# A change to a kernel

A Trainium2 kernel in raw Bass. Each change is traced through the code before it is run; then its result is given, and at the end why.

## The inputs

From the reference program:

~~~python
kernel_name = 'mk_gnn_preln_d1_gnn_r8_573406'
_drawn_inputs = setup_inputs
def setup_inputs(seed: int=0):
    np.random.seed(seed)
    _w = jnp.asarray
    def _rec_inputs():
        import jax
        import jax.numpy as jnp
        _gk = jax.random.key(seed)
        x = -0.000202 + 1 * jax.random.normal(jax.random.fold_in(_gk, 1), (6250, 128), jnp.float32)
        src = jax.random.randint(jax.random.fold_in(_gk, 2), (200000,), 0, 6250, jnp.int32)
        dst = jnp.minimum((6250 * jax.random.uniform(jax.random.fold_in(_gk, 3), (200000,)) ** 2.0).astype(jnp.int32), 49999)
        _o = jnp.argsort(dst, stable=True)
        src = src[_o]
        dst = dst[_o]
        edge_attr_128 = -5.16925e-05 + 1.00005 * jax.random.normal(jax.random.fold_in(_gk, 12), (200000, 128), jnp.float32)
        return (x, src, dst, edge_attr_128)
    x, src, dst, edge_attr_128 = _rec_inputs()
    def _L0_gnn_setup():
        import jax, jax.numpy as jnp
        import numpy as np
        C = 128
        N_NODES = 6250
        N_EDGES = 100000
        BN_EPS = 1e-05
        def batchnorm(h, w, b):
            mu = jnp.mean(h, axis=0)
            var = jnp.mean((h - mu) ** 2, axis=0)
            return (h - mu) * jax.lax.rsqrt(var + BN_EPS) * w + b
        key = jax.random.key(seed)
        ks = jax.random.split(key, 10)
        lim1 = 1.0 / np.sqrt(2 * C)
        lim2 = 1.0 / np.sqrt(2 * C)
        return {'x': jax.random.normal(ks[0], (N_NODES, C), dtype=jnp.float32), 'edge_index': jax.random.randint(ks[1], (2, N_EDGES), 0, N_NODES), 'edge_attr': jax.random.normal(ks[2], (N_EDGES, C), dtype=jnp.float32), 'u': jax.random.normal(ks[3], (256, C), dtype=jnp.float32), 'batch': jax.random.randint(ks[4], (N_NODES,), 0, 256), 'w1': jax.random.uniform(ks[5], (C, 2 * C), jnp.float32, -lim1, lim1), 'b1': jax.random.uniform(ks[6], (C,), jnp.float32, -lim1, lim1), 'bn1_w': jnp.ones((C,), jnp.float32), 'bn1_b': jnp.zeros((C,), jnp.float32), 'w2': jax.random.uniform(ks[7], (C, 2 * C), jnp.float32, -lim2, lim2), 'b2': jax.random.uniform(ks[8], (C,), jnp.float32, -lim2, lim2), 'bn2_w': jnp.ones((C,), jnp.float32), 'bn2_b': jnp.zeros((C,), jnp.float32)}
    _L0_gnn_all = _L0_gnn_setup()
    _L0_gnn_in = {k: v for k, v in _L0_gnn_all.items() if k in ('u', 'w1', 'b1', 'bn1_w', 'bn1_b', 'w2', 'b2', 'bn2_w', 'bn2_b')}
    del _L0_gnn_all
    return {'x': x, 'src': src, 'dst': dst, 'edge_attr_128': edge_attr_128, 'L0_gnn_u': _L0_gnn_in['u'], 'L0_gnn_w1': _L0_gnn_in['w1'], 'L0_gnn_b1': _L0_gnn_in['b1'], 'L0_gnn_bn1_w': _L0_gnn_in['bn1_w'], 'L0_gnn_bn1_b': _L0_gnn_in['bn1_b'], 'L0_gnn_w2': _L0_gnn_in['w2'], 'L0_gnn_b2': _L0_gnn_in['b2'], 'L0_gnn_bn2_w': _L0_gnn_in['bn2_w'], 'L0_gnn_bn2_b': _L0_gnn_in['bn2_b']}
def setup_inputs(seed=0):
    import zlib
    import numpy as np
    out = dict(_drawn_inputs(seed))
    spreads = {'L0_gnn_bn1_w': (1.0, 0.586),
     'L0_gnn_bn1_b': (0.0, 0.8),
     'L0_gnn_bn2_w': (1.0, 0.2),
     'L0_gnn_bn2_b': (0.0, 0.1)}
    factors = {'L0_gnn_b1': 8.0, 'L0_gnn_b2': 8.0}
    for name, (base, spread) in spreads.items():
        noise = np.random.default_rng([zlib.crc32(name.encode()), seed]).standard_normal(out[name].shape)
        drawn = base * np.exp(spread * noise) if base else spread * noise
        out[name] = jnp.asarray(drawn.astype(out[name].dtype))
    for name, factor in factors.items():
        out[name] = (out[name] * factor).astype(out[name].dtype)
    return out
~~~

## The kernel

This version passes the check below. Parts that the changes do not touch are left out, as marked.

~~~python
from contextlib import ExitStack
import concourse.bass as bass
from concourse import mybir
F32 = mybir.dt.float32
BF16 = mybir.dt.bfloat16
I32 = mybir.dt.int32
U32 = mybir.dt.uint32
ALU = mybir.AluOpType
ACT = mybir.ActivationFunctionType
AX_X = mybir.AxisListType.X
ds = bass.ds
P = 128
K = 4
GE = P * K
U = 12
H = 3
CU = U // H
EB = 6
NPS = 3
PU = U // 2
WIN = 48
HALF = 64
BANK = 512
# ... lines 24 to 29 stand in the diff
    eng.wait_ge(sem, value)
def norm(it, s, unroll):
    return it + s // unroll, s % unroll
def exists(it):
    return not (isinstance(it, int) and it < 0)
def gnn_kernel(nc, x, src, dst, edge_attr, w1, b1, bn1_w, bn1_b, w2, b2, bn2_w, bn2_b, out):
    N, C = x.shape
    E = edge_attr.shape[0]
    assert C == P
    NT = -(-N // P)
    NP = NT * P
    N_LAST = N - (NT - 1) * P
    LTURNS = NT // LT
    assert LTURNS * LT == NT
# ... lines 44 to 46 left out
    assert TURNS >= 3 and SHORT == EB and FULL % H == 0
# ... lines 48 to 50 left out
    BLK = -(-GROUPS // P)
# ... lines 52 to 55 left out
    SWIN = BANK
# ... lines 57 to 68 left out
    p_dram = nc.dram_tensor("p_table", [NP, C], F32, kind="Internal").ap()
# ... lines 70 to 72 left out
    base_dram = nc.dram_tensor("base_row_dram", [BLK * P], I32, kind="Internal").ap()
    with ExitStack() as ctx:
        def sb(name, shape, dt=F32):
            return ctx.enter_context(nc.sbuf_tensor(name, shape, dt))
        def sem(name):
            return ctx.enter_context(nc.semaphore(name))
        ps = ctx.enter_context(nc.psum_tensor("ps", [P, 8, BANK], F32))
        ident = sb("ident", [P, P])
        ones_bf = sb("ones_bf", [P, P], BF16)
        minus_half = sb("minus_half", [P, LT])
        minus_one = sb("minus_one", [P, LT])
        ln_eps = sb("ln_eps", [P, LT])
        iota = sb("iota", [P, SWIN])
# ... lines 86 to 93 stand in the diff
        agg_flat = agg[:, :, :].rearrange("p a n -> p (a n)")
        src_idx = sb("src_idx", [P, GROUPS, K], I32)
        rel_dst = sb("rel_dst", [P, GROUPS, K])
        abs_dst = sb("abs_dst", [P, GROUPS, K])
        base_row = sb("base_row", [1, BLK * P], I32)
        flag = sb("flag", [1, 1], I32)
        IB = BLK * GE
        assert 5 * IB <= 2 * TABLE
        raw = [agg_flat[:, i * IB:(i + 1) * IB] for i in range(5)]
        src_raw = raw[0].bitcast(I32).rearrange("p (j e) -> p j e", j=BLK)
        dst_raw = raw[1].bitcast(I32).rearrange("p (j e) -> p j e", j=BLK)
        src_f, dst_f, rel_f = [r.rearrange("p (j e) -> p j e", j=BLK) for r in raw[2:5]]
        dmin = sb("dmin", [P, BLK])
        dmax = sb("dmax", [P, BLK])
        dspan = sb("dspan", [P, BLK])
        dspan1 = sb("dspan1", [P, 1])
        span_all = sb("span_all", [1, 1])
        base_i = sb("base_i", [P, BLK], I32)
        edge_buf = sb("edge_buf", [P, 2 * EB + U + 4, GE])
        e_buf = edge_buf[:, 0:EB, :]
        z_buf = edge_buf[:, EB:2 * EB, :]
        g_buf = edge_buf[:, 2 * EB:2 * EB + U, :]
        t_buf = edge_buf[:, 2 * EB + U:, :]
# ... lines 117 to 119 left out
        idx_now = sb("idx_now", [P, U, K], I32)
        hot_bf = sb("hot_bf", [P, NPS, K, WIN], BF16)
        one_hot = sb("one_hot", [P, NPS, 2, K, HALF])
        win_rows = sb("win_rows", [P, 2, C])
        stats = sb("stats", [P, GROUPS, 6])
        src_space = src_idx[:, :, :].rearrange("p g k -> p (g k)").bitcast(F32)
        cnt_part, inv_part = [src_space[0:PARTS, i * COLS:(i + 1) * COLS] for i in range(2)]
        bn_mv = sb("bn_mv", [P, 2])
        bn_k = sb("bn_k", [P, 5])
        stats2 = sb("stats2", [P, CHF + 1, 6])
        bn2_mv = sb("bn2_mv", [P, 2])
        bn2_k = sb("bn2_k", [P, 5])
# ... lines 132 to 140 stand in the diff
        x_cleared = sem("x_cleared")
        x_first = sem("x_first")
        x_second = sem("x_second")
        x_in = sem("x_in")
        w_in = sem("w_in")
        vec_in = sem("vec_in")
        idx_cleared = sem("idx_cleared")
        src_in = sem("src_in")
        dst_in = sem("dst_in")
        ident_zero = sem("ident_zero")
        consts_ready = sem("consts_ready")
        w_turned = sem("w_turned")
        wT_ready = sem("wT_ready")
        idx_float = sem("idx_float")
        dminmax = sem("dminmax")
        rel_ready = sem("rel_ready")
        base_ready = sem("base_ready")
        base_out = sem("base_out")
        base_in = sem("base_in")
        span_step = sem("span_step")
        span_turned = sem("span_turned")
        flag_ready = sem("flag_ready")
        idx_turned = sem("idx_turned")
        idx_kept = sem("idx_kept")
# ... lines 165 to 177 stand in the diff
        idx_copied = sem("idx_copied")
        e_turned = sem("e_turned")
        eT_ready = sem("eT_ready")
        z_ready = sem("z_ready")
        z_counted = sem("z_counted")
        z_saved = sem("z_saved")
        bn_step = sem("bn_step")
        bn_root = sem("bn_root")
        bn1_ready = sem("bn1_ready")
        cnt_hot = sem("cnt_hot")
        cnt_ready = sem("cnt_ready")
        cnt_added = sem("cnt_added")
# ... lines 190 to 219 left out
        y_ready = sem("y_ready")
        y_kept = sem("y_kept")
        y_counted = sem("y_counted")
        bn2_ready = sem("bn2_ready")
        yexp_ready = sem("yexp_ready")
        ylin_ready = sem("ylin_ready")
        yelu_ready = sem("yelu_ready")
        yelu_turned = sem("yelu_turned")
        res_ready = sem("res_ready")
        res_out = [sem(f"res_out{s}") for s in range(U3)]
        e_full = edge_attr[0:FULL * GE, :].rearrange("(g p k) c -> p g (k c)", p=P, k=K)
        e_tail = edge_attr[FULL * GE:E, :].rearrange("(p k) c -> p (k c)", k=K)
# ... lines 232 to 237 stand in the diff
        iota_row = ps[:, 5, 0:WIN]
        y_bank = [ps[:, b, :] for b in range(U3)]
        turn_bank = [ps[:, U3 + b, :] for b in range(U3)]
        def uses(it, s, depth):
            return it * (U // depth) + s // depth
        def edge_turns(eng, turn):
            turn(0, U)
# ... lines 245 to 254 stand in the diff
            eng.dma_start(raw_idx[0:B_ROWS, BLK - 1, :], ids[b0:FULL * GE].rearrange("(g e) -> g e", e=GE)).then_inc(landed, 16)
            eng.dma_start(raw_idx[B_ROWS:B_ROWS + 1, BLK - 1, 0:TAIL_E],
                          ids[FULL * GE:E].rearrange("(g e) -> g e", g=1)).then_inc(landed, 16)
            eng.dma_start(raw_idx[B_ROWS:B_ROWS + 1, BLK - 1, TAIL_E:GE],
                          ids[FULL * GE:FULL * GE + GE - TAIL_E].rearrange("(g e) -> g e", g=1)).then_inc(landed, 16)
        def node_chunks(eng, step):
            for s in range(U3):
                step(0, s, CH)
            with eng.Fori(1, TURNS3) as it:
                for s in range(U3):
                    step(it, s, CH)
            step(TURNS3, 0, CH_TAIL)
        block = ctx.enter_context(nc.Block())
        @block.sync
        def _(sp):
            def load_x(t0, t1, landed):
# ... lines 271 to 294 stand in the diff
                wait(sp, e_turned, n - EB + H)
                sp.dma_start(e_buf[:, half * H:(half + 1) * H, :], e_full[:, ds(n, H), :]).then_inc(e_in[half], 16)
            def store_z(it, c):
                half = c % 2
                wait(sp, z_saved, count(it, c * H + H))
                sp.dma_start(z_dram[ds(it * CU + c, 1), :, :].rearrange("n p f -> (n p) f"),
                             z_buf[:, half * H:(half + 1) * H, :].rearrange("p a b -> p (a b)")).then_inc(z_out[half], 16)
            def turn_b(it, groups, base_step=False):
                for c in range(groups // H):
                    load_edges(it, c)
                    if base_step and c == 1:
                        sp.wait_ge(base_ready, 1)
# ... lines 307 to 313 left out
            with sp.Fori(1, TURNS) as it:
# ... lines 315 to 318 left out
            sp.dma_start(e_buf[0:TAIL_ROWS, 0, :], e_tail).then_inc(e_in[0], 16)
            for c in range(n_tail - 2, n_tail):
                store_z(TURNS, c)
            sp.wait_ge(z_saved, GROUPS)
            sp.dma_start(z_dram[CHUNKS, :, 0:TAIL_E], z_buf[:, 0, 0:TAIL_E]).then_inc(z_out[0], 16)
# ... lines 324 to 329 left out
            def load_z(it, c):
# ... lines 331 to 333 left out
                wait(sp, lin_ready, (it - 1) * PU + -(-(c * H + H) // 2))
                sp.dma_start(zi_buf[:, c * H:(c + 1) * H, :].rearrange("p a b -> p (a b)"),
                             z_dram[ds(it * CU + c, 1), :, :].rearrange("n p f -> (n p) f")).then_inc(z_in[c], 16)
# ... lines 337 to 342 left out
            def take_inverse(n):
                sp.dma_start(agg[:, 1, ds(n * COLS, COLS)], inv_dram[ds(n * COLS, COLS)].partition_broadcast(P)).then_inc(inv_in, 16)
# ... lines 345 to 359 left out
            with sp.Else():
                all_z_stored()
                sp.wait_ge(z_counted, GROUPS)
                with sp.Fori(0, CHUNKS) as n:
                    for s in range(H):
                        sp.wait_ge(slow_elu, n * H + s + 1)
                        sp.dma_start(e_buf[:, 0, :], z_dram[ds(n, 1), :, s * GE:(s + 1) * GE].rearrange("n p f -> (n p) f")).then_inc(slow_in, 16)
                sp.wait_ge(slow_elu, FULL + 1)
                sp.dma_start(e_buf[:, 0, 0:TAIL_E], z_dram[CHUNKS, :, 0:TAIL_E]).then_inc(slow_in, 16)
# ... lines 369 to 371 left out
                with sp.Fori(0, PARTS) as n:
                    take_inverse(n)
            def store_res(it, s):
                wait(sp, res_ready, it * U3 + s + 1)
                sp.dma_start(out_full[:, ds(it * U3 + s, 1), :, :].rearrange("p n t c -> p (n t) c"),
                             res_buf[:, s, :].rearrange("p (t c) -> p t c", c=C)).then_inc(res_out[s], 16)
            with sp.Fori(0, TURNS3) as it:
# ... lines 379 to 381 left out
            sp.dma_start(out[CHF * CH:N, :], res_buf[0:CH_TAIL, 0, 0:C]).then_inc(res_out[0], 16)
# ... lines 383 to 386 left out
        def _(pool):
            pool.memset(src_raw[:, BLK - 1, :], 0).then_inc(idx_cleared, 1)
            pool.memset(dst_raw[:, BLK - 1, :], 0).then_inc(idx_cleared, 1)
            pool.memset(x_sb[:, NT - 1, :], 0.0).then_inc(x_cleared, 1)
            pool.memset(ident[:, :], 0.0).then_inc(ident_zero, 1)
# ... lines 392 to 397 left out
            pool.affine_select(out=ident[:, :], in_=ident[:, :], compare_op=ALU.not_equal, fill=1.0,
                               base=0, pattern=[[-1, P]], channel_multiplier=1).then_inc(consts_ready, 1)
            pool.wait_ge(consts_ready, 6)
            for i in range(LTURNS):
                tiles = slice(i * LT, (i + 1) * LT)
                pool.wait_ge(ln_step, (i + 1) * LT)
                pool.tensor_tensor(rstd[:, tiles], ln_mv[:, tiles, 1], ln_eps[:, :], ALU.add).then_inc(ln_root, 1)
                pool.wait_ge(ln_root, 3 * i + 1)
                pool.tensor_tensor(rstd[:, tiles], rstd[:, tiles], minus_half[:, :], ALU.pow).then_inc(ln_root, 1)
                pool.wait_ge(ln_root, 3 * i + 2)
                pool.tensor_tensor(ln_bias[:, tiles], ln_mv[:, tiles, 0], rstd[:, tiles], ALU.mult).then_inc(ln_root, 1)
                pool.wait_ge(ln_root, 3 * i + 3)
                pool.tensor_tensor(ln_bias[:, tiles], ln_bias[:, tiles], minus_one[:, :], ALU.mult).then_inc(ln_ready, 1)
            def take_indices(it, c, n):
                for s in range(c * H, c * H + H):
                    wait(pool, g_in[s], 16 * K * it)
                pool.tensor_copy(idx_now[:, c * H:c * H + n, :], src_idx[:, ds(count(it, c * H), n), :]).then_inc(idx_copied, 1)
            def gather(s, rows):
                for k in range(K):
                    pool.indirect_dma_start(
                        out=g_buf[0:rows, s, k * C:(k + 1) * C], out_offset=None,
                        in_=p_dram[:, :],
                        in_offset=bass.IndirectOffsetOnAxis(ap=idx_now[0:rows, s, k:k + 1].bitcast(U32), axis=0),
                    ).then_inc(g_in[s], 16)
            def turn_b(it, groups):
                for c in range(groups // H):
                    pool.wait_ge(idx_copied, it * CU + c + 1)
                    wait(pool, z_ready, count(it - 1, c * H + H))
                    if isinstance(it, int) and it == 0 and c == 1:
                        pool.wait_ge(idx_kept, BLK)
                    if isinstance(it, int) and it == TURNS and c == groups // H - 1:
                        take_indices(TURNS, c + 1, 1)
                    else:
                        take_indices(*norm(it, c + 1, CU), H)
                    for s in range(c * H, c * H + H):
# ... lines 433 to 439 stand in the diff
            gather(SHORT, TAIL_ROWS)
            pool.wait_ge(bn_step, 1)
            pool.tensor_scalar(bn_k[:, 0:1], bn_mv[:, 1:2], BN_EPS, None, ALU.add).then_inc(bn_root, 1)
            pool.wait_ge(bn_root, 1)
            pool.tensor_tensor(bn_k[:, 0:1], bn_k[:, 0:1], minus_half[:, 0:1], ALU.pow).then_inc(bn_root, 1)
            def line(it, q, groups, cols):
                m = it * PU + q
                for c in sorted({2 * q // H, (2 * q + groups - 1) // H}):
                    pool.wait_ge(z_in[c], 16 * (it + 1))
                wait(pool, lin_turned, m - NPS + 1)
            def line_now(it, q, groups, cols):
                f = q % NPS * 2
                pool.tensor_scalar(f_buf[:, f:f + 2, :].rearrange("p a b -> p (a b)")[:, 0:cols],
                                   zi_buf[:, 2 * q:2 * q + 2, :].rearrange("p a b -> p (a b)")[:, 0:cols],
                                   bn_k[:, 1:2], bn_k[:, 4:5], ALU.mult, ALU.add).then_inc(lin_ready, 1)
# ... lines 455 to 479 left out
            def ratio(it, s, cols):
                n = it * U3 + s
                cs = ds(n * CH, cols)
                wait(pool, mean_ready, n - U3 + 1)
                pool.tensor_tensor(ratio_buf[:, s, 0:cols], agg[:, 0, cs], agg[:, 1, cs], ALU.mult).then_inc(ratio_ready, 1)
            node_chunks(pool, ratio)
            pool.wait_ge(bn_step, 6)
            pool.tensor_scalar(bn2_k[:, 0:1], bn2_mv[:, 1:2], BN_EPS, None, ALU.add).then_inc(bn_root, 1)
# ... lines 488 to 490 left out
        def _(pe):
            pe.wait_ge(consts_ready, 6)
            pe.wait_ge(w_in, 32)
            for i, w in enumerate((w1_sb, w2_sb)):
                for j in range(2):
                    last = pe.transpose(ps[:, 6, (2 * i + j) * C:(2 * i + j + 1) * C], w[:, j * C:(j + 1) * C], ident[:, :])
            last.then_inc(w_turned, 1)
            def turn_indices(what, ready, value, first):
                pe.wait_ge(ready, value)
                for n in range(first, first + BLK):
                    if n >= 2:
                        pe.wait_ge(idx_kept, n - 1)
# ... lines 503 to 530 stand in the diff
                if s % H == 0:
                    pe.wait_ge(e_in[s // H % 2], 16 * (uses(it, s, EB) + 1))
                wait(pe, eT_ready, n - NPS + 1)
                for k in range(K):
                    last = pe.transpose(edge_bank[s % NPS][:, k * rows:(k + 1) * rows],
                                        e_buf[0:rows, s % EB, k * C:(k + 1) * C], ident[0:rows, 0:rows])
                last.then_inc(e_turned, 1)
            def product(it, s, rows):
                n = count(it, s)
                bank = z_bank[s % NPS]
                pe.wait_ge(eT_ready, n + 1)
                wait(pe, z_saved, n - NPS + 1)
                pe.matmul(bank[:, 0:K * rows], wT[:, 1, :], t_buf[:, s % NPS, 0:K * rows], start=True, stop=False)
                pe.wait_ge(g_in[s], 16 * K * (it + 1))
                for k in range(K):
                    last = pe.matmul(bank[:, k * rows:(k + 1) * rows], g_buf[0:rows, s, k * C:(k + 1) * C],
                                     ident[0:rows, 0:rows], start=False, stop=(k == K - 1))
                last.then_inc(z_ready, 1)
            def window_counts(it, s, rows):
                n = count(it, s)
                pe.wait_ge(cnt_hot, n + 1)
                wait(pe, cnt_added, n)
                for k in range(K):
                    last = pe.matmul(win_bank[s % 2][:, 0:WIN], ones_bf[0:rows, :], hot_bf[0:rows, s % NPS, k, :],
                                     start=(k == 0), stop=(k == K - 1))
                last.then_inc(cnt_ready, 1)
# ... lines 557 to 568 left out
            pe.wait_ge(z_saved, GROUPS)
            pe.wait_ge(cnt_added, GROUPS + 1)
            pair_bank = [ps[:, 2 * b:2 * b + 2, :] for b in range(2)]
            def turn_lines(it, q, groups, rows):
                m = it * PU + q
                f = q % NPS * 2
                pe.wait_ge(lin_ready, m + 1)
                wait(pe, elu_ready, m - 2 + 1)
                for g in range(groups):
                    for k in range(K):
                        last = pe.transpose(pair_bank[q % 2][0:rows, g, k * C:(k + 1) * C],
                                            f_buf[:, f + g, k * rows:(k + 1) * rows], ident[:, :])
                last.then_inc(lin_turned, 1)
            def windows(it, q, groups, rows):
# ... lines 583 to 585 left out
                wait(pe, rows_copied, m)
                for k in range(K):
                    for g in range(groups):
                        last = pe.matmul(ps[g * HALF:(g + 1) * HALF, 4, 0:C], one_hot[0:rows, q % NPS, g, k, :],
                                         m_buf[0:rows, q % NPS * 2 + g, k * C:(k + 1) * C],
                                         start=(k == 0), stop=(k == K - 1), tile_position=(0, g * HALF))
                last.then_inc(win_ready, 1)
            def turn_windows(it, q, groups):
# ... lines 594 to 596 left out
                wait(pe, win_added, 2 * (m - 1))
                pe.transpose(ps[:, 6 + q % 2, 0:used], win_rows[0:used, q % 2, :], ident[0:used, 0:used]).then_inc(win_turned, 1)
# ... lines 599 to 619 left out
            with pe.Else():
                def slow_group(n, rows):
                    pe.wait_ge(slow_elu, n + 2)
                    for k in range(K):
                        last = pe.transpose(edge_bank[0][0:rows, k * C:(k + 1) * C],
                                            z_buf[:, 0, k * rows:(k + 1) * rows], ident[:, :])
                    last.then_inc(slow_turned, 1)
                    with pe.Fori(0, NWIN) as w:
# ... lines 628 to 631 left out
                        hot = z_buf[0:rows, 2:2 + K, :]
                        for k in range(K):
                            pe.matmul(win_bank[0][:, :], g_buf[0:rows, 0, k * C:(k + 1) * C], hot[:, k, :],
                                      start=(k == 0), stop=(k == K - 1))
                        for k in range(K):
                            last = pe.matmul(win_bank[1][:, :], ones_bf[0:rows, :], hot[:, k, :].bitcast(BF16)[:, 1:2 * SWIN:2],
                                             start=(k == 0), stop=(k == K - 1))
                        last.then_inc(slow_win, 1)
                with pe.Fori(0, FULL) as n:
                    slow_group(n, P)
                slow_group(FULL, TAIL_ROWS)
            def node_product(it, s, cols):
                n = it * U3 + s
                pe.wait_ge(mean_ready, n + 1)
                wait(pe, y_kept, n - U3 + 1)
                cs = ds(n * CH, cols)
                pe.matmul(y_bank[s][:, 0:cols], wT[:, 2, :], hT[:, cs], start=True, stop=False)
                pe.matmul(y_bank[s][:, 0:cols], wT[:, 3, :], t_buf[:, s, 0:cols], start=False, stop=True).then_inc(y_ready, 1)
            def turn_nodes(it, s, cols):
                n = it * U3 + s
                pe.wait_ge(yelu_ready, n + 1)
                wait(pe, res_ready, n - U3 + 1)
                for t in range(-(-cols // P)):
                    rows = min(P, cols - t * P)
                    last = pe.transpose(turn_bank[s][0:rows, t * C:(t + 1) * C], node_buf[:, s, t * P:t * P + rows], ident[:, :])
                last.then_inc(yelu_turned, 1)
            node_chunks(pe, node_product)
            node_chunks(pe, turn_nodes)
        @block.scalar
# ... lines 661 to 667 stand in the diff
                    act.wait_ge(idx_turned, n + 1)
# ... lines 669 to 690 stand in the diff
            def keep_eT(it, s, rows):
                n = count(it, s)
                act.wait_ge(e_turned, n + 1)
                wait(act, z_ready, n - NPS + 1)
                act.activation(t_buf[:, s % NPS, 0:K * rows], edge_bank[s % NPS][:, 0:K * rows], ACT.Copy).then_inc(eT_ready, 1)
            def keep_z(it, s, rows):
                n = count(it, s)
                act.wait_ge(z_ready, n + 1)
# ... lines 699 to 711 stand in the diff
            keep_z(*TAIL, TAIL_ROWS)
            def exponent(it, q, groups, rows):
                m = it * PU + q
                act.wait_ge(lin_turned, m + 1)
                wait(act, win_ready, m - NPS + 1)
                f = q % NPS * 2
                b = q % 2 * 2
                act.activation(m_buf[0:rows, f:f + groups, :], ps[0:rows, b:b + groups, :], ACT.Exp,
                               bias=minus_one[0:rows, 0:1]).then_inc(exp_ready, 1)
            def copy_rows(it, q, groups):
                m = it * PU + q
                used = groups * HALF
                act.wait_ge(win_ready, m + 1)
                wait(act, win_turned, m - 2 + 1)
                act.activation(win_rows[0:used, q % 2, :], ps[0:used, 4, 0:C], ACT.Copy).then_inc(rows_copied, 1)
# ... lines 727 to 741 left out
            with act.Else():
                def slow_group(n, rows):
                    act.wait_ge(slow_in, 16 * (n + 1))
                    act.activation(t_buf[:, 0, 0:K * rows], e_buf[:, 0, 0:K * rows], ACT.Exp,
                                   bias=bn_k[:, 3:4], scale=bn_k[:, 1:2]).then_inc(slow_exp, 1)
                    act.wait_ge(slow_turned, n + 2)
                    act.wait_ge(slow_win, n * NWIN + 1)
                    act.activation(g_buf[0:rows, 0, :], edge_bank[0][0:rows, :], ACT.Copy).then_inc(slow_edges, 1)
                with act.Fori(0, FULL) as n:
                    slow_group(n, P)
                slow_group(FULL, TAIL_ROWS)
            def keep_y(it, s, cols):
                n = it * U3 + s
                act.wait_ge(y_ready, n + 1)
                act.activation(hT[:, ds(n * CH, cols)], y_bank[s][:, 0:cols], ACT.Identity, bias=vecs[:, 2:3]).then_inc(y_kept, 1)
            def node_exponent(it, s, cols):
                n = it * U3 + s
                wait(act, yelu_turned, n - U3 + 1)
                act.activation(t_buf[:, s, 0:cols], hT[:, ds(n * CH, cols)], ACT.Exp,
                               bias=bn2_k[:, 3:4], scale=bn2_k[:, 1:2]).then_inc(yexp_ready, 1)
                act.activation(node_buf[:, s, 0:cols], hT[:, ds(n * CH, cols)], ACT.Identity,
                               bias=bn2_k[:, 4:5], scale=bn2_k[:, 1:2]).then_inc(ylin_ready, 1)
            node_chunks(act, keep_y)
            act.wait_ge(bn2_ready, 1)
# ... lines 766 to 804 stand in the diff
            dve.tensor_reduce(dmin[:, :], dst_f, AX_X, ALU.min).then_inc(dminmax, 1)
            dve.tensor_reduce(dmax[:, :], dst_f, AX_X, ALU.max).then_inc(dminmax, 1)
            dve.wait_ge(dminmax, 2)
            for j in range(BLK):
                dve.tensor_scalar(rel_f[:, j, :], dst_f[:, j, :], dmin[:, j:j + 1], None, ALU.subtract).then_inc(rel_ready, 1)
            dve.tensor_copy(base_i[:, :], dmin[:, :]).then_inc(base_ready, 1)
            dve.tensor_tensor(dspan[:, :], dmax[:, :], dmin[:, :], ALU.subtract).then_inc(span_step, 1)
            dve.wait_ge(span_step, 1)
            dve.tensor_reduce(dspan1[:, :], dspan[:, :], AX_X, ALU.max).then_inc(span_step, 1)
            dve.wait_ge(span_turned, 1)
            dve.tensor_reduce(span_all[:, :], ps[0:1, 6, 0:P], AX_X, ALU.max).then_inc(span_step, 1)
            dve.wait_ge(span_step, 3)
# ... lines 817 to 822 left out
            def statistics(it, s, rows):
                n = count(it, s)
                dve.wait_ge(z_saved, n + 1)
                dve.bn_stats(stats[:, ds(n, 1), :].rearrange("p n f -> p (n f)"), z_buf[:, s % EB, 0:K * rows]).then_inc(z_counted, 1)
            def hot(matrix, n, groups, rows, columns):
                return dve.tensor_tensor(
                    matrix,
                    rel_dst[0:rows, ds(n, groups), :].rearrange("p n k -> p (n k)").unsqueeze(2).to_broadcast([rows, groups * K, WIN]),
                    columns[0:rows, :].unsqueeze(1).to_broadcast([rows, groups * K, WIN]),
                    ALU.is_equal)
            def count_hot(it, s, rows):
                n = count(it, s)
                wait(dve, cnt_ready, n - NPS + 1)
                hot(hot_bf[0:rows, s % NPS, :, :], n, 1, rows, iota[:, 0:WIN]).then_inc(cnt_hot, 1)
            def add_counts(it, s):
                n = count(it, s)
                base = dve.value_load(base_row[0:1, ds(n, 1)], min_val=0, max_val=N - 1)
                dve.wait_ge(cnt_ready, n + 1)
                dve.wait_ge(cnt_added, n + 1)
                table = agg[:, 1, ds(base, WIN)]
                dve.tensor_tensor(table, table, win_bank[s % 2][:, 0:WIN], ALU.add).then_inc(cnt_added, 1)
# ... lines 844 to 856 left out
            def bn_constants(mv, k, weight, bias, first, root):
                dve.wait_ge(bn_root, root)
                dve.tensor_tensor(k[:, 1:2], k[:, 0:1], weight, ALU.mult).then_inc(bn_step, 1)
                dve.wait_ge(bn_step, first + 1)
                dve.tensor_tensor(k[:, 2:3], mv[:, 0:1], k[:, 1:2], ALU.mult).then_inc(bn_step, 1)
                dve.wait_ge(bn_step, first + 2)
                dve.tensor_tensor(k[:, 3:4], bias, k[:, 2:3], ALU.subtract).then_inc(bn_step, 1)
                dve.wait_ge(bn_step, first + 3)
                dve.tensor_scalar(k[:, 4:5], k[:, 3:4], 1.0, None, ALU.add).then_inc(bn_step, 1)
                dve.wait_ge(bn_step, first + 4)
            dve.wait_ge(z_counted, GROUPS)
            dve.bn_aggr(bn_mv[:, :], stats[:, :, :].rearrange("p n f -> p (n f)")).then_inc(bn_step, 1)
            bn_constants(bn_mv, bn_k, vecs[:, 0:1], vecs[:, 1:2], 1, 2)
            dve.engine_nop().then_inc(bn1_ready, 1)
            def elu(it, q, groups, rows):
                m = it * PU + q
                f = q % NPS * 2
# ... lines 874 to 876 left out
                dve.scalar_tensor_tensor(out=edges, in0=edges, scalar=1.0, in1=ps[0:rows, b:b + groups, :],
                                         op0=ALU.min, op1=ALU.max).then_inc(elu_ready, 1)
            def sum_hot(it, q, groups, rows):
                m = it * PU + q
                wait(dve, win_ready, m - NPS + 1)
                hot(one_hot[0:rows, q % NPS, 0:groups, :, 0:WIN].rearrange("p g k w -> p (g k) w"),
                    count(it, 2 * q), groups, rows, iota_row).then_inc(hot_ready, 1)
            def add_window(it, q, g):
                n = count(it, 2 * q + g)
                base = dve.value_load(base_row[0:1, ds(n, 1)], min_val=0, max_val=N - 1)
                dve.wait_ge(win_turned, it * PU + q + 1)
                wait(dve, win_added, n)
                table = agg[:, 0, ds(base, WIN)]
                dve.tensor_tensor(table, table, ps[:, 6 + q % 2, g * HALF:g * HALF + WIN], ALU.add).then_inc(win_added, 1)
            def invert_counts():
# ... lines 892 to 896 left out
                dve.scalar_tensor_tensor(out=inv_part, in0=cnt_part, scalar=1.0, in1=inv_part, op0=ALU.min, op1=ALU.mult).then_inc(cnt_step, 1)
# ... lines 898 to 923 left out
            with dve.Else():
# ... lines 925 to 929 left out
                def slow_group(n, rows):
                    line = z_buf[:, 0, 0:K * rows]
# ... lines 932 to 934 left out
                    dve.tensor_scalar(line, e_buf[:, 0, 0:K * rows], bn_k[:, 1:2], bn_k[:, 4:5], ALU.mult, ALU.add).then_inc(slow_lin, 1)
# ... lines 936 to 939 left out
                    dve.tensor_copy(now, abs_dst[:, ds(n, 1), :].rearrange("p n k -> p (n k)")).then_inc(slow_dst, 1)
                    with dve.Fori(0, NWIN) as w:
# ... lines 942 to 944 left out
                        for k in range(K):
                            last = dve.tensor_scalar(z_buf[:, 2 + k, :], iota[:, :], now[:, k:k + 1], None, ALU.is_equal)
                        last.then_inc(slow_hot, 1)
# ... lines 948 to 950 left out
                        table = agg[:, :, ds(w * SWIN, SWIN)]
                        dve.tensor_tensor(table, table, ps[:, 6:8, :], ALU.add).then_inc(slow_added, 1)
                        dve.wait_ge(slow_added, step + 2)
                with dve.Fori(0, FULL) as n:
# ... lines 955 to 957 left out
            def mean(it, s, cols):
                n = it * U3 + s
                dve.wait_ge(ratio_ready, n + 1)
                wait(dve, y_ready, n - U3 + 1)
                dve.scalar_tensor_tensor(out=t_buf[:, s, 0:cols], in0=agg[:, 1, ds(n * CH, cols)], scalar=0.0,
                                         in1=ratio_buf[:, s, 0:cols], op0=ALU.is_gt, op1=ALU.subtract).then_inc(mean_ready, 1)
            def node_statistics(it, s, cols):
                n = it * U3 + s
                dve.wait_ge(y_kept, n + 1)
                dve.bn_stats(stats2[:, ds(n, 1), :].rearrange("p n f -> p (n f)"), hT[:, ds(n * CH, cols)]).then_inc(y_counted, 1)
# ... lines 968 to 974 left out
            def residual(it, s, cols):
                n = it * U3 + s
                tiles = -(-cols // P)
                rows = min(P, cols)
                dve.wait_ge(yelu_turned, n + 1)
                wait(dve, res_out[s], 16 * it)
                dve.scalar_tensor_tensor(out=res_buf[0:rows, s, 0:tiles * C], in0=turn_bank[s][0:rows, 0:tiles * C], scalar=-1.0,
                                         in1=x_sb[0:rows, ds(n * (CH // P), tiles), :].rearrange("p t c -> p (t c)"),
                                         op0=ALU.add, op1=ALU.add).then_inc(res_ready, 1)
            LAG = 2
            for first, second in ((mean, node_statistics), (node_elu, residual)):
                def turn_nodes(it, chunks, cols):
                    for s in range(chunks):
                        first(it, s, cols)
# ... lines 989 to 992 left out
                with dve.Fori(1, TURNS3) as it:
# ... lines 994 to 997 left out
                if first is mean:
                    dve.wait_ge(y_counted, CHF + 1)
                    dve.bn_aggr(bn2_mv[:, :], stats2[:, :, :].rearrange("p n f -> p (n f)")).then_inc(bn_step, 1)
                    bn_constants(bn2_mv, bn2_k, vecs[:, 3:4], vecs[:, 4:5], 6, 4)
                    dve.engine_nop().then_inc(bn2_ready, 1)
_INS = ["x", "src", "dst", "edge_attr_128", "L0_gnn_w1", "L0_gnn_b1", "L0_gnn_bn1_w", "L0_gnn_bn1_b",
# ... lines 1004 to 1020 left out
~~~

## The check

Each version is built for the chip and then run in the instruction-level simulator with its race detector on. The run must end, and the outputs must be finite and agree with the reference within bounds. A version can fail by a data race, a semaphore race, a deadlock, NaN or inf, wrong values, a read of memory that it has not written, or a refusal by the build. The simulator fills memory that was never written with NaN and refuses most reads of bytes that still belong to an earlier tile.

## Change 1, to the kernel above

~~~diff
--- before.py
+++ after.py
@@ -24,6 +24,7 @@
 LN_EPS = 1e-5
 BN_EPS = 1e-5
 LT = 7
+ACT_TILES = 3
 def wait(eng, sem, value):
     if isinstance(value, int) and value <= 0:
         return
@@ -86,8 +87,7 @@
         w1_sb = sb("w1_sb", [P, 2 * C])
         w2_sb = sb("w2_sb", [P, 2 * C])
         wT = sb("wT", [P, 4, C])
-        b1_rows = sb("b1_rows", [P, C])
-        vecs = sb("vecs", [P, 5])
+        vecs = sb("vecs", [P, 6])
         x_sb = sb("x_sb", [P, NT, C])
         hT = sb("hT", [P, NP])
         agg = sb("agg", [P, 2, TABLE])
@@ -132,9 +132,8 @@
         ratio_buf = edge_buf[:, 0:U3, :]
         res_buf = edge_buf[:, U3:2 * U3, :]
         node_buf = g_buf[:, 0:U3, :]
-        h_st = e_buf[:, 0:2, :].rearrange("p a b -> p (a b)")[:, 0:LT * P]
-        hT_st = e_buf[:, 2:4, :].rearrange("p a b -> p (a b)")[:, 0:LT * P]
-        p_st = e_buf[:, 4:6, :].rearrange("p a b -> p (a b)")[:, 0:LT * P]
+        x_st = [e_buf[:, b:b + 2, :].rearrange("p a b -> p (a b)")[:, 0:LT * P] for b in (0, 2)]
+        p_st = [z_buf[:, b:b + 2, :].rearrange("p a b -> p (a b)")[:, 0:LT * P] for b in (0, 2)]
         ln_st = g_buf[:, 0, 0:NT * 6].rearrange("p (t f) -> p t f", f=6)
         ln_mv = g_buf[:, 1, 0:NT * 2].rearrange("p (t f) -> p t f", f=2)
         rstd, ln_bias = [g_buf[:, 2, i * NT:(i + 1) * NT] for i in range(2)]
@@ -165,13 +164,13 @@
         ln_step = sem("ln_step")
         ln_root = sem("ln_root")
         ln_ready = sem("ln_ready")
-        h_ready = sem("h_ready")
-        h_turned = sem("h_turned")
-        hT_copied = sem("hT_copied")
-        hT_saved = sem("hT_saved")
+        x_scaled = sem("x_scaled")
+        x_scaled2 = sem("x_scaled2")
+        x_turned = sem("x_turned")
+        hT_kept = sem("hT_kept")
         p_product = sem("p_product")
-        p_added = sem("p_added")
-        p_out = sem("p_out")
+        p_kept = sem("p_kept")
+        p_out = [sem(f"p_out{b}") for b in range(2)]
         e_in = [sem(f"e_in{h}") for h in range(2)]
         z_out = [sem(f"z_out{h}") for h in range(2)]
         g_in = [sem(f"g_in{s}") for s in range(U)]
@@ -232,6 +231,8 @@
         out_full = out[0:CHF * CH, :].rearrange("(n t p) c -> p n t c", p=P, t=CH // P)
         def count(it, s):
             return it * U + s
+        tr_bank = [ps[:, b:b + 2, :].rearrange("p a b -> p (a b)")[:, 0:LT * P] for b in (0, 4)]
+        p_bank = [ps[:, b:b + 2, :].rearrange("p a b -> p (a b)")[:, 0:LT * P] for b in (2, 6)]
         edge_bank = [ps[:, b, :] for b in range(NPS)]
         z_bank = [ps[:, NPS + b, :] for b in range(NPS)]
         win_bank = [ps[:, 6 + b, :] for b in range(2)]
@@ -245,10 +246,12 @@
             with eng.Fori(1, TURNS) as it:
                 turn(it, U)
             turn(TURNS, SHORT)
-        def node_turns(eng, turn, first=0, last=LTURNS):
-            turn(first)
-            with eng.Fori(first + 1, last) as it:
-                turn(it)
+        def scale_tiles(eng, it, tiles, scale):
+            eng.wait_ge(ln_ready, it + 1)
+            wait(eng, x_turned, it - 1)
+            for t in tiles:
+                tile = it * LT + t
+                scale(x_st[it % 2][:, t * P:(t + 1) * P], x_sb[:, tile, :], rstd[:, tile:tile + 1], ln_bias[:, tile:tile + 1])
         def load_indices(eng, raw_idx, ids, landed):
             b0 = (BLK - 1) * P * GE
             eng.dma_start(raw_idx[:, 0:BLK - 1, :], ids[0:b0].rearrange("(j g e) -> g j e", g=P, e=GE)).then_inc(landed, 16)
@@ -271,24 +274,20 @@
                 sp.dma_start(x_sb[:, t0:t1, :], x[t0 * P:t1 * P, :].rearrange("(t p) c -> p t c", p=P)).then_inc(landed, 16)
             last_x = NT - 1
             load_x(0, LT, x_first)
-            sp.wait_ge(idx_cleared, 1)
-            load_indices(sp, src_raw, src, src_in)
             load_x(LT, 3 * LT, x_second)
             load_x(3 * LT, last_x, x_in)
             sp.wait_ge(x_cleared, 1)
             sp.dma_start(x_sb[0:N_LAST, last_x, :], x[last_x * P:N, :]).then_inc(x_in, 16)
             sp.wait_ge(idx_cleared, 2)
+            load_indices(sp, src_raw, src, src_in)
             load_indices(sp, dst_raw, dst, dst_in)
-            for i, v in enumerate((bn1_w, bn1_b, b2, bn2_w, bn2_b)):
+            for i, v in enumerate((bn1_w, bn1_b, b2, bn2_w, bn2_b, b1)):
                 sp.dma_start(vecs[:, i:i + 1], v.rearrange("(c o) -> c o", o=1)).then_inc(vec_in, 16)
             p_view = p_dram.rearrange("(n t p) c -> p n t c", p=P, t=LT)
-            def turn_a(it):
-                sp.wait_ge(p_added, it + 1)
-                sp.dma_start(p_view[:, ds(it, 1), :, :].rearrange("p n t c -> p (n t) c"),
-                             p_st.rearrange("p (t c) -> p t c", c=C)).then_inc(p_out, 16)
-            node_turns(sp, turn_a)
-            sp.wait_ge(p_out, 16 * LTURNS)
-            sp.wait_ge(hT_saved, LTURNS)
+            for it in range(LTURNS):
+                sp.wait_ge(p_kept, it + 1)
+                sp.dma_start(p_view[:, it, :, :], p_st[it % 2].rearrange("p (t c) -> p t c", c=C)).then_inc(p_out[it % 2], 16)
+            sp.wait_ge(x_turned, LTURNS)
             def load_edges(it, c):
                 n = count(it, c * H)
                 half = c % 2
@@ -433,7 +432,8 @@
                         gather(s, P)
             pool.wait_ge(idx_kept, 1)
             take_indices(0, 0, H)
-            pool.wait_ge(p_out, 16 * LTURNS)
+            for b in range(2):
+                pool.wait_ge(p_out[b], 16 * ((LTURNS + 1 - b) // 2))
             edge_turns(pool, turn_b)
             pool.wait_ge(idx_copied, CHUNKS + 1)
             pool.wait_ge(z_ready, count(TURNS - 1, SHORT + 1))
@@ -503,28 +503,34 @@
                     for k in range(K):
                         last = pe.transpose(ps[:, 7 - n % 2, k * P:(k + 1) * P], what[:, n - first, k:GE:K], ident[:, :])
                     last.then_inc(idx_turned, 1)
-            tr_bank = ps[:, 0:2, :].rearrange("p a b -> p (a b)")
-            p_bank = ps[:, 2:4, :].rearrange("p a b -> p (a b)")
             pe.wait_ge(wT_ready, 2)
-            def turn_a(it):
-                wait(pe, hT_copied, it)
+            def turn_x(it):
+                pe.wait_ge(x_scaled, (it + 1) * ACT_TILES)
+                pe.wait_ge(x_scaled2, (it + 1) * (LT - ACT_TILES))
+                wait(pe, hT_kept, it - 1)
                 for t in range(LT):
-                    pe.wait_ge(h_ready, it * LT + t + 1)
-                    last = pe.transpose(tr_bank[:, t * P:(t + 1) * P], h_st[:, t * P:(t + 1) * P], ident[:, :])
-                last.then_inc(h_turned, 1)
-                pe.wait_ge(hT_copied, it + 1)
-                wait(pe, p_added, it)
+                    last = pe.transpose(tr_bank[it % 2][:, t * P:(t + 1) * P], x_st[it % 2][:, t * P:(t + 1) * P], ident[:, :])
+                last.then_inc(x_turned, 1)
+            def table(it):
+                pe.wait_ge(hT_kept, it + 1)
+                wait(pe, p_kept, it - 1)
                 for t in range(LT):
-                    last = pe.matmul(p_bank[:, t * P:(t + 1) * P], hT_st[:, t * P:(t + 1) * P], wT[:, 0, :], start=True, stop=True)
+                    tile = it * LT + t
+                    last = pe.matmul(p_bank[it % 2][:, t * P:(t + 1) * P], hT[:, tile * P:(tile + 1) * P], wT[:, 0, :], start=True, stop=True)
                 last.then_inc(p_product, 1)
-            node_turns(pe, turn_a)
+            turn_x(0)
+            for it in range(LTURNS):
+                if it + 1 < LTURNS:
+                    turn_x(it + 1)
+                table(it)
+            pe.wait_ge(p_kept, LTURNS - 1)
             turn_indices(src_f, idx_float, 1, 0)
             turn_indices(rel_f, rel_ready, BLK, BLK)
             turn_indices(dst_f, rel_ready, BLK, 2 * BLK)
             pe.wait_ge(span_step, 2)
             pe.wait_ge(idx_kept, 3 * BLK)
             pe.transpose(ps[0:1, 6, 0:P], dspan1[:, 0:1], ident[:, :]).then_inc(span_turned, 1)
-            pe.wait_ge(p_added, LTURNS)
+            pe.wait_ge(p_kept, LTURNS)
             pe.wait_ge(flag_ready, 1)
             def turn_edges(it, s, rows):
                 n = count(it, s)
@@ -661,7 +667,6 @@
         def _(act):
             act.dma_start(w1_sb[:, :], w1).then_inc(w_in, 16)
             act.dma_start(w2_sb[:, :], w2).then_inc(w_in, 16)
-            act.dma_start(b1_rows[:, :], b1.partition_broadcast(P)).then_inc(vec_in, 16)
             def keep_indices(kept, first):
                 for n in range(first, first + BLK):
                     j = n - first
@@ -669,22 +674,23 @@
                     size = min(P, GROUPS - j * P)
                     act.activation(kept[:, j * P:j * P + size, :].rearrange("p g k -> p k g"),
                                    ps[:, 7 - n % 2, :].rearrange("p (k g) -> p k g", k=K)[:, :, 0:size], ACT.Copy).then_inc(idx_kept, 1)
-            tr_bank = ps[:, 0:2, :].rearrange("p a b -> p (a b)")
-            def rectify(it):
-                act.wait_ge(ln_ready, it + 1)
-                wait(act, h_turned, it)
-                for t in range(LT):
-                    act.activation(h_st[:, t * P:(t + 1) * P], x_sb[:, ds(it * LT + t, 1), :].rearrange("p n c -> p (n c)"),
-                                   ACT.Relu, bias=ln_bias[:, ds(it * LT + t, 1)], scale=rstd[:, ds(it * LT + t, 1)]).then_inc(h_ready, 1)
-            def copy_hT(it):
-                act.wait_ge(h_turned, it + 1)
-                wait(act, p_product, it)
-                wait(act, hT_saved, it)
-                act.activation(hT_st, tr_bank[:, 0:LT * P], ACT.Copy).then_inc(hT_copied, 1)
-            def turn_a(it):
-                rectify(it)
-                copy_hT(it)
-            node_turns(act, turn_a)
+            def scale(out_, x_tile, factor, shift):
+                act.activation(out_, x_tile, ACT.Identity, bias=shift, scale=factor).then_inc(x_scaled, 1)
+            def keep_hT(it):
+                act.wait_ge(x_turned, it + 1)
+                act.activation(hT[:, it * LT * P:(it + 1) * LT * P], tr_bank[it % 2], ACT.Relu).then_inc(hT_kept, 1)
+            def keep_table(it):
+                act.wait_ge(p_product, it + 1)
+                wait(act, p_out[it % 2], 16 * (it // 2))
+                act.activation(p_st[it % 2], p_bank[it % 2], ACT.Copy).then_inc(p_kept, 1)
+            scale_tiles(act, 0, range(ACT_TILES), scale)
+            for it in range(LTURNS):
+                if it + 1 < LTURNS:
+                    scale_tiles(act, it + 1, range(ACT_TILES), scale)
+                keep_hT(it)
+                if it > 0:
+                    keep_table(it - 1)
+            keep_table(LTURNS - 1)
             keep_indices(src_idx, 0)
             keep_indices(rel_dst, BLK)
             keep_indices(abs_dst, 2 * BLK)
@@ -699,13 +705,15 @@
                 if s % H == 0:
                     wait(act, z_out[s // H % 2], 16 * uses(it, s, EB))
                 wait(act, z_counted, n - EB + 1)
-                act.activation(z_buf[:, s % EB, 0:K * rows], z_bank[s % NPS][:, 0:K * rows], ACT.Copy).then_inc(z_saved, 1)
+                act.activation(z_buf[:, s % EB, 0:K * rows], z_bank[s % NPS][:, 0:K * rows], ACT.Identity,
+                               bias=vecs[:, 5:6]).then_inc(z_saved, 1)
             def turn_b(it, groups):
                 for s in range(groups):
                     keep_eT(it, s, P)
                     before, slot = norm(it, s - 1, U)
                     if exists(before):
                         keep_z(before, slot, P)
+            act.wait_ge(vec_in, 16 * 6)
             edge_turns(act, turn_b)
             keep_eT(*TAIL, TAIL_ROWS)
             keep_z(TURNS, SHORT - 1, P)
@@ -766,39 +774,31 @@
             node_chunks(act, node_exponent)
         @block.vector
         def _(dve):
-            p_bank = ps[:, 2:4, :].rearrange("p a b -> p (a b)")
             def layer_statistics(it):
                 for t in range(it * LT, it * LT + LT):
                     dve.bn_stats(ln_st[:, t, :], x_sb[:, t, :])
                 dve.drain()
                 for t in range(it * LT, it * LT + LT):
                     dve.bn_aggr(ln_mv[:, t, :], ln_st[:, t, :]).then_inc(ln_step, 1)
-            def node_table(it):
-                dve.wait_ge(hT_copied, it + 1)
-                dve.tensor_copy(hT[:, ds(it * LT * P, LT * P)], hT_st).then_inc(hT_saved, 1)
-                dve.wait_ge(p_product, it + 1)
-                wait(dve, p_out, 16 * it)
-                dve.tensor_tensor(p_st.rearrange("p (t c) -> p t c", c=C), p_bank[:, 0:LT * P].rearrange("p (t c) -> p t c", c=C),
-                                  b1_rows[:, :].unsqueeze(1).to_broadcast([P, LT, C]), ALU.add).then_inc(p_added, 1)
+            def scale(out_, x_tile, factor, shift):
+                dve.tensor_scalar(out_, x_tile, factor, shift, ALU.mult, ALU.add).then_inc(x_scaled2, 1)
             dve.wait_ge(x_first, 16)
             layer_statistics(0)
             dve.wait_ge(w_turned, 1)
             dve.tensor_copy(wT[:, 0:3, :].rearrange("p a b -> p (a b)"), ps[:, 6, 0:3 * C]).then_inc(wT_ready, 1)
             dve.tensor_scalar(wT[:, 3, :], ps[:, 6, 3 * C:4 * C], -1.0, None, ALU.mult).then_inc(wT_ready, 1)
-            AHEAD = 3
-            dve.wait_ge(x_second, 16)
-            for it in range(1, AHEAD):
-                layer_statistics(it)
-            dve.wait_ge(x_in, 32)
-            layer_statistics(AHEAD)
-            dve.wait_ge(vec_in, 16 * 6)
             for it in range(LTURNS):
-                node_table(it)
-                if it + 1 + AHEAD < LTURNS:
-                    layer_statistics(it + 1 + AHEAD)
-                if it == AHEAD:
+                if it == 0:
+                    dve.wait_ge(x_second, 16)
+                if it == 2:
+                    dve.wait_ge(x_in, 32)
+                if it + 1 < LTURNS:
+                    layer_statistics(it + 1)
+                scale_tiles(dve, it, range(ACT_TILES, LT), scale)
+                if it == LTURNS - 3:
                     dve.wait_ge(src_in, 64)
                     dve.tensor_copy(src_f, src_raw).then_inc(idx_float, 1)
+            dve.wait_ge(vec_in, 16 * 6)
             dve.wait_ge(dst_in, 64)
             dve.tensor_copy(dst_f, dst_raw).then_inc(idx_float, 1)
             dve.wait_ge(idx_float, 2)
~~~

### Trace

1. The diff, hunk by hunk.
 - `ACT_TILES = 3` is new. `b1_rows` goes, and `vecs` grows to 6 columns.
 - Staging: `x_st` is two buffers in `e_buf` slots 0-1 and 2-3; `p_st` is two in `z_buf` slots 0-1 and 2-3.
 - Semaphores: `x_scaled`, `x_scaled2`, `x_turned`, `hT_kept`, `p_kept` and two `p_out` replace six.
 - PSUM: `tr_bank` is banks 0-1 and 4-5; `p_bank` is banks 2-3 and 6-7.
 - `scale_tiles` replaces `node_turns`.
 - sync: index loads reordered, b1 as sixth vector, stores to alternating `p_out`, wait on `x_turned`.
 - gpsimd: waits on both `p_out`.
 - tensor: `turn_x` and `table`, pipelined.
 - scalar: `scale`, `keep_hT`, `keep_table`, b1 added in `keep_z`.
 - vector: `scale` for tiles 3 to 6, statistics one turn ahead.

2. Sizes. N = 6250 gives NT = 49, LT = 7, LTURNS = 7. LT*P = 896 floats fits in two 512-wide slots or banks; tile 3 ends at column 512, so no matmul output crosses a bank. Each is `start=True, stop=True` on its own columns, so clearing bits in the bank harms no open sum.

3. Does the scale reuse `x_st` too early? `wait(eng, x_turned, it - 1)`: turn 2 waits for 1, so `turn_x(0)` has read buffer 0. Turn 6 waits for 5, so `turn_x(4)` is done. Tensor waits `x_scaled >= (it+1)*3` and `x_scaled2 >= (it+1)*4`; range(3) and range(3, 7) supply exactly those. Each semaphore has one incrementing engine working in order. Both engines write disjoint columns. Closed by these two waits.

4. Are the scale inputs ready? `ln_ready >= it + 1` comes from gpsimd after `ln_root` 3i+3, so `rstd` and `ln_bias` are complete. `x_sb`: turn 0 needs `x_first`, statistics 1 and 2 (tiles 7-20) follow `x_second`, and statistics 3 follow `x_in >= 32` at it == 2. Scalar reads `x_sb` only behind `ln_ready`, which follows those statistics. Fine.

5. PSUM reuse. `turn_x(it)` waits `hT_kept >= it - 1`: turn 2 needs 1, meaning `keep_hT(0)` has read banks 0-1. `table(it)` waits `p_kept >= it - 1`: table 2 needs `keep_table(0)`. While scalar reads one pair, tensor writes another: turn_x(1) in 4-5 against keep_hT(0) in 0-1, and table(1) in 6-7 against keep_table(0) in 2-3. Bank 6 first held the turned weights; vector reads them and tensor waits `wT_ready >= 2` before everything here. No collision is left.

6. Is there a cycle? Scalar: scale 0; scale 1, keep_hT 0; scale 2, keep_hT 1, keep_table 0; and so on. Tensor: turn_x 0, turn_x 1, table 0, turn_x 2, table 1. Scalar's scale 2 needs `x_turned` 1, met by turn_x(0). Turn_x(1) needs both scales of turn 1; vector issues statistics 2 before its scale 1, which needs no turn. Table 0 needs keep_hT(0), reached after scale 1; scale 1 needs `ln_ready` 2, hence statistics 1, issued before vector's scale 0. Middle trip it = 3: scale 4 needs x_turned 3; turn_x(2) needs hT_kept 1, already given. keep_table(2) needs table(2), behind turn_x(3), whose scales precede. Last: `keep_table(6)` needs p_product 7; table(6) needs hT_kept 7 and p_kept 5. keep_table(5) is in scalar's trip 6. The chain advances each trip.

7. Vector stops at it == 4 for `src_in >= 64`. The sync queue issues four src loads after `idx_cleared` 2, which gpsimd raises before anything waits on vector; none depends on turn 5. No deadlock there. `vec_in` 96 is now six sync DMAs, issued before the stores; vector and scalar wait only for the full total.

8. `p_st` reuse: `keep_table(it)` waits `p_out[it % 2] >= 16*(it//2)`: turn 2 wants 16, turn 3 wants 16 on the other, turn 6 wants 48. Stores to one semaphore never overlap, since store 2 needs keep_table(2), which waited for store 0. The Trainium skill's DMA page warns that two DMAs in flight on one semaphore confuse counts; that cannot occur here. Gpsimd waits 16*4 and 16*3, matching stores 0,2,4,6 and 1,3,5.

9. Does phase b overwrite staging in flight? Edge loads into `e_buf` follow `x_turned >= 7`, after the last transpose has read `x_st`. `keep_z` writes `z_buf`, where stores might still read: its `z_ready` follows `pe.wait_ge(g_in[s], ...)`, gathers are issued only after both `p_out` totals, so all stores have landed. Gathers also overwrite `rstd` and `ln_bias` in `g_buf`; the same totals follow the last scale through turn_x(6), table(6), keep_table(6). Ordered.

10. Index transposes use banks 7 and 6. Last odd table is turn 5; `pe.wait_ge(p_kept, LTURNS - 1)` is 6, after `keep_table(5)`. Turn 6 sits in banks 2-3, still readable. Edge banks 0-2 and z banks 3-5 begin after `p_kept` 7, and `hT_kept` 7 was awaited in table(6). Closed.

11. Values. Transpose then Relu equals Relu then transpose. Vector gives x*rstd + ln_bias by mult then add with two fp32 scalars. `hT` columns it*896 onward match tile order, and `table` takes `tile*P`. The row b1 moves from p to z: `bank` has `wT[:, 1, :]` as stationary operand, so output channels lie on partitions, and `g_buf` times identity puts channels there too. Hence `bias=vecs[:, 5:6]` is the right axis, added once per edge, before z is stored or counted. Scalar waits `vec_in` 96 first. The tail uses the same `keep_z`. Padding rows are zeros, hence finite.

12. Operand legality. Identity and Relu read PSUM and write fp32 SBUF on scalar; pointer bias and scale are [P, 1]. Relu without a bias argument relies on the default, unlike the printed calls; the ScalarE page allows an immediate bias. `p_view[:, it, :, :]` and `p_st` are both [128, 7, 128]. SBUF shrinks; semaphores grow by one. Whether left-out lines name a removed semaphore is not visible; the printed users are all converted.

13. Weighing up. No fault has been found. The riskiest new access is the reuse of `z_buf` as `p_st` beside `keep_z`, closed by gpsimd's waits on both `p_out` before any gather. The forecast is a pass; residual doubt is the default Relu bias and the unprinted lines.

Verdict before the run: it passes the check (chance of passing: 88 in 100).

### Result

The version passed the check. It also gave the right result on a Trainium2 chip.

## Why change 1 passed

A near version failed with a semaphore race:

~~~text
SemaphoreRace: Activation (I-3285) waits for semaphore $133 p_out >= 16, which can be met by SP (I-73) (incremented it to 16) and also by SP (I-75) (incremented it to 32): on hardware the wait may pass after either.
~~~

From that version to this one:

~~~diff
--- before.py
+++ after.py
@@ -171,5 +171,5 @@
         p_product = sem("p_product")
         p_kept = sem("p_kept")
-        p_out = sem("p_out")
+        p_out = [sem(f"p_out{b}") for b in range(2)]
         e_in = [sem(f"e_in{h}") for h in range(2)]
         z_out = [sem(f"z_out{h}") for h in range(2)]
@@ -287,5 +287,5 @@
             for it in range(LTURNS):
                 sp.wait_ge(p_kept, it + 1)
-                sp.dma_start(p_view[:, it, :, :], p_st[it % 2].rearrange("p (t c) -> p t c", c=C)).then_inc(p_out, 16)
+                sp.dma_start(p_view[:, it, :, :], p_st[it % 2].rearrange("p (t c) -> p t c", c=C)).then_inc(p_out[it % 2], 16)
             sp.wait_ge(x_turned, LTURNS)
             def load_edges(it, c):
@@ -433,5 +433,6 @@
             pool.wait_ge(idx_kept, 1)
             take_indices(0, 0, H)
-            pool.wait_ge(p_out, 16 * LTURNS)
+            for b in range(2):
+                pool.wait_ge(p_out[b], 16 * ((LTURNS + 1 - b) // 2))
             edge_turns(pool, turn_b)
             pool.wait_ge(idx_copied, CHUNKS + 1)
@@ -681,5 +682,5 @@
             def keep_table(it):
                 act.wait_ge(p_product, it + 1)
-                wait(act, p_out, 16 * (it - 1))
+                wait(act, p_out[it % 2], 16 * (it // 2))
                 act.activation(p_st[it % 2], p_bank[it % 2], ACT.Copy).then_inc(p_kept, 1)
             scale_tiles(act, 0, range(ACT_TILES), scale)
~~~

The place most easily broken is the reuse of the two `p_st` buffers, whose stores can be in flight together. `keep_table(2)` overwrites buffer 0, so it must know that store 0 has landed. `wait(act, p_out[it % 2], 16 * (it // 2))` with one semaphore per buffer says exactly that: turn 2 needs 16 on `p_out[0]`, and store 2, the next to raise it, is issued only after `p_kept` reaches 3, hence after that wait.

The near version had one `p_out` and `wait(act, p_out, 16 * (it - 1))`, which is 16 at turn 2. Stores 0 and 1 are both issued without waiting for each other. The message says the wait for `p_out >= 16` can be met by SP I-73 and also by SP I-75; these are likely stores 0 and 1. On the chip the count could fill from store 1's early engine completions while store 0 still reads its buffer. The rule comes from the message and from the Trainium skill's DMA page: one semaphore per in-flight slot.

The trace in hindsight. Step 8 decided the case: it ran the waits as 16, 16 and 48, matched the totals of 4 and 3 stores, and showed that store 2 cannot overlap store 0. Step 13 ranked the `z_buf` reuse beside `keep_z` above it, though the near version broke at the `p_st` wait of step 8.

Step 12 is false in "unlike the printed calls": the printed `ACT.Copy` calls in `keep_eT` and `copy_rows` also pass no bias. Its "Identity and Relu read PSUM" holds for `keep_z` and `keep_hT`, but the Identity in scalar's `scale` reads `x_sb`, which is in SBUF. The pass settles its doubt about the default bias of Relu, on the simulator and on the chip, and the doubt about unprinted uses of removed semaphores, which rested on left-out lines.

To carry over. When a change double-buffers a staging tile that is emptied by DMA, check whether two stores can be in flight on one semaphore when a partial count is awaited; if the uncounted one is ordered neither after the wait nor after the increments that the wait counts, the wait races. One semaphore per buffer cures this where that buffer's next store is ordered after the wait or after the counted increments.
